# A change to a kernel

A Trainium2 kernel in raw Bass. Each change is traced through the code before it is run; then its result is given, and at the end why.

## The inputs

From the reference program:

~~~python
kernel_name = 'mk_decoder_postln_d2_seqx_r2_49fa31'
~~~

The reference program's inputs, by name, type and shape:

~~~text
x: float32 [2, 2048, 512]
ctx_1024: float32 [2, 77, 512]
L0_attn_A: float32 [512, 16, 16]
L0_attn_Bp: float32 [512, 16]
L0_attn_Cp: float32 [512, 16]
L0_attn_Dp: float32 [512]
L0_attn_Wg: float32 [512, 512]
L0_attn_bg: float32 [512]
L0_attn_gamma: float32 [512]
L0_attn_beta: float32 [512]
L0_xattn_Wk: float32 [512, 512]
L0_xattn_Wv: float32 [512, 512]
L0_xattn_bv: float32 [512]
L0_xattn_Wq: float32 [512, 512]
L0_xattn_bq: float32 [512]
L0_xattn_Wo: float32 [512, 512]
L0_xattn_bo: float32 [512]
L0_ffn_w_gate: float32 [1536, 512]
L0_ffn_w_up: float32 [1536, 512]
L0_ffn_w_down: float32 [512, 1536]
L1_attn_in_proj_w: float32 [2048, 512]
L1_attn_conv_w: float32 [1024, 1, 4]
L1_attn_conv_b: float32 [1024]
L1_attn_x_proj_w: float32 [33, 1024]
L1_attn_dt_proj_w: float32 [1024, 1]
L1_attn_dt_proj_b: float32 [1024]
L1_attn_A_log: float32 [16]
L1_attn_D: float32 [1024]
L1_attn_out_proj_w: float32 [512, 1024]
L1_attn_ln_g: float32 [1024]
L1_attn_ln_b: float32 [1024]
L1_xattn_Wq: float32 [512, 512]
L1_xattn_bq: float32 [512]
L1_xattn_Wk: float32 [512, 512]
L1_xattn_bk: float32 [512]
L1_xattn_Wv: float32 [512, 512]
L1_xattn_bv: float32 [512]
L1_xattn_Wo: float32 [512, 512]
L1_xattn_bo: float32 [512]
L1_ffn_rhs: float32 [512, 512]
~~~

## The kernel

This version passes the check below. Parts that the changes do not touch are left out, as marked.

~~~python
from contextlib import ExitStack
import numpy as np
import concourse.bass as bass
from concourse import mybir
ALU = mybir.AluOpType
ACT = mybir.ActivationFunctionType
AX = mybir.AxisListType
F32 = mybir.dt.float32
BF16 = mybir.dt.bfloat16
I16 = mybir.dt.int16
B, L, D = 2, 2048, 512
T = B * L
P = 128
KD = D // P
LC = 77
N0 = 16
CH = 8
G = D // CH
TAU = 16
# ... lines 20 to 23 left out
HID = 1536
HB_ = HID // P
MAGIC = 12582912.0
LV = 7
Q16 = 32767.0
TB = 512
# ... lines 30 to 35 left out
        engines = [nc.gpsimd, nc.vector, nc.scalar, nc.tensor, nc.sync]
        for i, sem in enumerate(self.sems):
# ... lines 38 to 43 left out
    def sb(self, name, shape, dt=F32):
        return self.ctx.enter_context(self.nc.sbuf_tensor(f"{self.stage}_{name}", shape, dt))
    def ps(self, name, shape, dt=F32):
        return self.ctx.enter_context(self.nc.psum_tensor(f"{self.stage}_{name}", shape, dt))
    def sem(self, name, free=0):
        self.sems.append(self.nc.alloc_semaphore(name=f"{self.stage}_{name}"))
        if free:
            self.free[self.sems[-1].name] = free
        return self.sems[-1]
# ... lines 53 to 57 left out
def front_stage(nc, x_t, wg_t, bg, xgp, ac_pk, b_pk, dp_pk, e0, mask, ident, keep, hp_d, ctx_t, cw, ffn_w, ffn_t):
# ... lines 59 to 66 left out
    WIDE = 128
    NC = B * LC
    WT = 12
    with ExitStack() as ctx:
# ... lines 71 to 75 left out
        acin, bin_, dp = s.sb("acin", [P, G, 17]), s.sb("bin", [P, G]), s.sb("dp", [P, G])
# ... lines 77 to 80 left out
        r1, r2 = r[:, :, :, 0:16], r[:, :, :, 16:16 + WIDE]
# ... lines 82 to 221 left out
        def _(pe):
# ... lines 223 to 234 left out
            def turn_weights(j, o):
                n = j // 3
                pe.wait_ge(f3, 1 + n + 1)
                for k in range(4):
                    cols = slice((j % 3 * 4 + k) * P, (j % 3 * 4 + k + 1) * P)
# ... lines 240 to 303 left out
        def _(act):
# ... lines 305 to 322 left out
            def store_weights(j, o):
# ... lines 324 to 329 left out
                if n < 8:
                    rows = dst[:, :, (n % 4 * 3 + q) * P:(n % 4 * 3 + q + 1) * P]
                else:
                    rows = dst[:, 4 * q:4 * q + 4, n % 4 * P:(n % 4 + 1) * P]
                act.dma_start(rows, wt[:, 4 * q:4 * q + 4]).then_inc(fst[q], 16)
# ... lines 335 to 380 left out
        def _(dve):
            dve.wait_ge(cst, 1 + 16 * 6)
            def product(t):
                nb, e = t // KD, t % KD
                p = nb // 2
                dve.wait_ge(gated, 1 + t + 1)
                dve.wait_ge(x_in[nb % 2], 1 + nb // 2 * 16 + 16)
                if p >= 2:
                    dve.wait_ge(stored, 1 + 16 * KD * (p - 1))
                o = xg[:, p % 2, e, :, nb % 2 * 32:(nb % 2 + 1) * 32]
                nc.vector.tensor_tensor(o, x[:, nb % 2, e].rearrange("p (j t) -> p t j", t=TAU),
                                        pg[:, t % 2].rearrange("p (j t) -> p t j", t=TAU), ALU.mult).then_inc(prod, 1)
            def evict(i, m, u):
# ... lines 394 to 397 left out
                if n:
                    nc.vector.tensor_copy(r1[:, u, :, 16 - 2 * n:16 - n], ps1[:, u, :, 0:n])
                    nc.vector.tensor_copy(r2[:, u, :, 16 + n:16 + 2 * n], ps2[:, u, :, 16:16 + n])
                if m == 4:
                    nc.vector.tensor_copy(r2[:, u, :, 32:33], ps2[:, u, :, 16:17])
                if m == HM:
                    nc.vector.scalar_tensor_tensor(out=h[:, groups(i, u)], in0=ps1[:, u, :, 0], scalar=e0s[:, 0:1], in1=dp[:, groups(i, u)],
# ... lines 405 to 407 left out
                nc.vector.tensor_copy(r2[:, u, :, 0:16], ps2[:, u, :, 0:16]).then_inc(ev[u], 1)
# ... lines 409 to 413 left out
            def quantise(n, part):
# ... lines 415 to 427 left out
                elif part == 3:
                    dve.wait_ge(f1, 1 + n + 1)
                    nc.vector.tensor_scalar(wf[:, b], wf[:, b], MAGIC, MAGIC, ALU.add, ALU.subtract).then_inc(f2, 1)
# ... lines 431 to 433 left out
            for c, (i, m, u) in enumerate(STEPS):
                if c >= NS:
                    evict(*STEPS[c - NS])
                    if c % EVERY == 1 and c > EVERY:
                        product(c // EVERY - 1)
# ... lines 439 to 443 left out
            product(TILES - 1)
def ssm_stage(nc, xgp, keep, hp_d, ygp):
# ... lines 446 to 450 left out
    with ExitStack() as ctx:
# ... lines 452 to 461 left out
        S = s.sb("S", [P, 2, GB, CW])
# ... lines 463 to 474 left out
        def groups(i, u):
            return slice((2 * i + u) * GB, (2 * i + u + 1) * GB)
# ... lines 477 to 615 left out
NU = 4
class Norms:
    def __init__(self, s, name, parts=1):
        self.parts = parts
        self.st = s.sb(name + "_st", [P, NU, parts, 6])
# ... lines 621 to 623 left out
        self.stats, self.seen, self.aggr, self.root, self.rstd = [
            s.sem(f"{name}_{n}") for n in ("stats", "seen", "aggr", "root", "rstd")]
    def mean_rstd(self, nc, dve, i):
        dve.wait_ge(self.stats, 1 + i * NU + NU)
        dve.sem_inc(self.seen)
        for u in range(NU):
            nc.vector.bn_aggr(self.mv[:, u], self.st[:, u]).then_inc(self.aggr, 1)
# ... lines 631 to 636 left out
    def apply(self, nc, out, src, u):
        return nc.vector.tensor_scalar(out, src, self.mv[:, u, 0:1], self.rs[:, u:u + 1], ALU.subtract, ALU.mult)
def attn0_stage(nc, ygp, x_d, gamma, beta, bo, ident, keep, x2_d, ffn_t, hand):
    SC = float(D) ** -0.5
    NB = T // P // NU
# ... lines 642 to 645 left out
    with ExitStack() as ctx:
# ... lines 647 to 659 left out
        r2, x2 = s.sb("r2", [P, 2, NU, D]), s.sb("x2", [P, NU, D])
        am, am1 = s.sb("am", [P, T // P]), s.sb("am1", [P, 1])
        amr, xsc = s.sb("amr", [1, 1]), s.sb("xsc", [P, 1])
        st, mv = s.sb("st", [P, 3, NU, 6]), s.sb("mv", [P, 3, NU, 2])
# ... lines 664 to 673 left out
        sc, mxo, nmo, ex, rpo, prn, ptr, pte, vo, res, x2ok, amo = [s.sem(n) for n in (
            "sc", "mxo", "nmo", "ex", "rpo", "prn", "ptr", "pte", "vo", "res", "x2ok", "amo")]
        stats, aggr, root, rstd, mrs = [s.sem(n) for n in ("stats", "aggr", "root", "rstd", "mrs")]
        s.start()
        block = ctx.enter_context(nc.Block())
        xr = x_d.rearrange("(b j t) d -> b t j d", b=B, t=TAU)
# ... lines 680 to 687 left out
        def used(it):
            k = norms(it)
            return slice(k[0], k[-1] + 1)
        @block.sync
        def _(sp):
# ... lines 693 to 695 left out
            def load_x(n):
                for u in range(NU):
                    sp.dma_start(x[:, n % 2, u], xr[n // PB, n % PB * NU + u]).then_inc(xin[n % 2], 16)
# ... lines 699 to 707 left out
            def load_weights(c):
                w, h = (1, 0)[c // 3], slice(c % 3 * TB, (c % 3 + 1) * TB)
# ... lines 710 to 749 left out
        def _(pe):
# ... lines 751 to 759 left out
            def turn_x1(m):
                pe.wait_ge(res, 1 + max(m - 1, 0) * NU)
# ... lines 762 to 768 left out
            def scores(m):
                pe.wait_ge(ex, 1 + m * NU)
                keys = slice(m // PB * LC, (m // PB + 1) * LC)
# ... lines 772 to 778 left out
            def attend(m):
# ... lines 780 to 785 left out
                for u in range(NU):
                    if u > 1:
                        pe.wait_ge(res, 1 + m * NU + u - 1)
# ... lines 789 to 809 left out
        def _(act):
            act.wait_ge(set_, 4)
            for it in range(ITS):
                n, c, m, d = batch(it, 0), batch(it, 2), batch(it, 3), batch(it, LAG[X2])
                if m is not None:
                    act.wait_ge(nmo, 1 + m + 1)
                    act.wait_ge(ptr, 1 + m)
                    for u in range(NU):
                        nc.scalar.activation(pr[:, u], sps[:, u * LC:(u + 1) * LC], ACT.Exp, bias=nm[:, u:u + 1], scale=SC, accum_out=sm[:, u:u + 1]).then_inc(ex, 1)
# ... lines 819 to 823 left out
                if it == ITS - 1:
                    for u in range(NU):
# ... lines 826 to 830 left out
                        nc.scalar.activation(x2[:, u], r2[:, d % 2, u], ACT.Identity, bias=mr[:, X2, u:u + 1], scale=rs[:, X2, u:u + 1]).then_inc(x2ok, 1)
# ... lines 832 to 841 left out
                if n is not None:
                    act.wait_ge(sums, 1 + max(n - 1, 0) * NU)
                    for u in range(NU):
                        nc.scalar.activation(a[:, n % 2, u], yps[:, u], ACT.Identity, bias=mr[:, A, u:u + 1], scale=rs[:, A, u:u + 1]).then_inc(aok, 1)
                if d is not None:
                    act.wait_ge(stored, 1 + d * NU * 16)
                    act.wait_ge(amo, 1 + d * NU)
                    for u in range(NU):
                        nc.scalar.activation(x2[:, u], r2[:, d % 2, u], ACT.Identity, bias=mr[:, X2, u:u + 1], scale=rs[:, X2, u:u + 1]).then_inc(x2ok, 1)
        @block.vector
        def _(dve):
            done = 0
            for it in range(ITS - 1):
# ... lines 855 to 860 left out
                if n is not None:
                    for u in range(NU):
                        dve.wait_ge(ytr, 1 + n * NU + u + 1)
                        nc.vector.bn_stats(st[:, A, u], yps[:, u]).then_inc(stats, 1)
                if b is not None:
# ... lines 866 to 869 left out
                    for u in range(NU):
                        dve.wait_ge(sums, 1 + b * NU + u + 1)
                        nc.vector.bn_stats(st[:, X1, u], a[:, b % 2, u]).then_inc(stats, 1)
                if d is not None:
                    for u in range(NU):
                        dve.wait_ge(res, 1 + d * NU + u + 1)
                        nc.vector.bn_stats(st[:, X2, u], r2[:, d % 2, u]).then_inc(stats, 1)
                for k in norms(it):
                    for u in range(NU):
                        done += 1
                        dve.wait_ge(stats, 1 + done)
                        nc.vector.bn_aggr(mv[:, k, u], st[:, k, u]).then_inc(aggr, 1)
# ... lines 882 to 895 left out
                if b is not None:
                    for u in range(NU):
                        nc.vector.tensor_scalar(x1[:, b % 4, u], a[:, b % 2, u], mv[:, X1, u, 0:1], rs[:, X1, u:u + 1],
                                                ALU.subtract, ALU.mult).then_inc(x1ok, 1)
                for u in range(NU):
                    if m is not None:
                        dve.wait_ge(vo, 1 + m * NU + u + 1)
                        nc.vector.tensor_tensor(r2[:, m % 2, u], big[:, u % 2], x1[:, m % 4, u], ALU.add).then_inc(res, 1)
# ... lines 904 to 906 left out
                    if m == NB - 1:
                        dve.wait_ge(res, 1 + m * NU + u + 1)
                        nc.vector.bn_stats(st[:, X2, u], r2[:, m % 2, u]).then_inc(stats, 1)
                        done += 1
                        dve.wait_ge(stats, 1 + done)
                        dve.wait_ge(root, 1 + it + 1)
                        nc.vector.bn_aggr(mv[:, X2, u], st[:, X2, u]).then_inc(aggr, 1)
# ... lines 914 to 936 left out
class Scale:
    def __init__(self, s, name, keep):
        self.c, self.r, self.t = [s.sb(f"{name}_{k}", [P, 1]) for k in "crt"]
        self.s, self.mul = keep
# ... lines 941 to 950 left out
    def dve_chain(self, nc, dve, unit=None):
# ... lines 952 to 956 left out
        nc.vector.reciprocal(self.mul, self.s).then_inc(self.chain, 1)
        dve.wait_ge(self.chain, 4)
        if unit is not None:
            nc.vector.tensor_scalar(self.mul, self.mul, unit, None, ALU.mult).then_inc(self.chain, 1)
            dve.wait_ge(self.chain, 5)
        nc.vector.sem_inc(self.ok)
CW_ = 2048
NT_ = HB_ * T // CW_
def ffn_stage(nc, R0, downT, ffn_t, hand, x2_d, up_d, gate_d, g2_d, x3_d):
    NB = T // TB
    NG = NB * HB_
    NO, NZ, NC_ = 6, 3, 6
    AHEAD, NPC = 5, 3
    HP = HB_ // NPC
    with ExitStack() as ctx:
        s = Scope(nc, ctx, "ff")
        idn, scx, R1, x = hand["idn"], hand["scx"], hand["w"], hand["x"]
        xs_s, xs_mul = scx[:, 0:1], scx[:, 1:2]
        gs, us, s2, os_ = [Scale(s, n, (scx[:, 2 * i:2 * i + 1], scx[:, 2 * i + 1:2 * i + 2])) for i, n in enumerate(("gs", "us", "s2", "os"), 1)]
# ... lines 976 to 981 stand in the diff
        z = s.sb("z", [P, NZ, CW_])
        ps = s.ps("ps", [P, 8, TB])
        nn = Norms(s, "nn")
        po = ps.rearrange("p (v b) t -> p v (b t)", v=2)
        xt = R0.rearrange("p (n k t) -> p n k t", k=KD, t=TB)
        gv = R1[:, KD * HID:KD * HID + 2 * CW_].rearrange("p (w t) -> p w t", w=2)
        upT, gateT = [R1[:, i * KD * HID:(i + 1) * KD * HID].rearrange("p (k h) -> p k h", k=KD) for i in range(2)]
# ... lines 989 to 998 stand in the diff
        dnl = s.sem("dnl")
        cgi, czi = [[s.sem(f"{n}{b}") for b in range(NC_)] for n in ("cgi", "czi")]
        dgi, dzi = [[s.sem(f"{n}{v}") for v in range(2)] for n in ("dgi", "dzi")]
        s.start()
        block = ctx.enter_context(nc.Block())
        xr, yr = [d.rearrange("(n a p) d -> n p a d", a=4, p=P) for d in (x2_d, x3_d)]
        gate_v, up_v, g2_v = [d.rearrange("(h p) (c t) -> h c p t", p=P, t=CW_) for d in (gate_d, up_d, g2_d)]
        up_b, g2_b = [d.rearrange("(h p) t -> p h t", p=P) for d in (up_d, g2_d)]
# ... lines 1007 to 1011 left out
        def rest():
            return range(first(NT_), 2 * NG)
        def source(m):
            return m % HB_, m // HB_
# ... lines 1016 to 1020 left out
        def held(m):
            return chained(m) >= NT_ - NZ
# ... lines 1023 to 1037 left out
        def _(sp):
            def load_x(n):
                sp.wait_ge(trd, 1 + n * KD)
                sp.dma_start(x[:], xr[n]).then_inc(xin, 16)
            def store_tile(t):
                n, h = t % NG // HB_, t % HB_
                dst = gate_d if t < NG else up_d
                sp.wait_ge(mxd, 1 + t + 1)
                sp.dma_start(dst[h * P:(h + 1) * P, n * TB:(n + 1) * TB], o[:, t % NO]).then_inc(st[t % NO], 16)
# ... lines 1047 to 1052 left out
            sp.dma_start(downT[:], ffn_t[2]).then_inc(dnl, 16)
            for n in range(NB):
                if n + 2 < NB:
                    load_x(n + 2)
                for h in range(HB_):
                    store_tile(n * HB_ + h)
            for r in range(NO):
                sp.wait_ge(st[r], 1 + NG // NO * 16)
# ... lines 1061 to 1075 left out
            def early_up(m, used):
                k = NG + 3 * HB_ + m
                sp.wait_ge(mm, 1 + used)
                sp.wait_ge(st[k % NO], 1 + (k // NO + 1) * 16)
                load_up(m)
            def block_done(n):
                return NG + (n + 1) * HB_
            for i in range(NT_):
# ... lines 1084 to 1102 left out
                if i + 3 < NT_:
# ... lines 1104 to 1107 left out
                    store_tile(j)
            early_g2(1, NG)
            early_up(1, NG)
            for t in rest():
                store_tile(t)
            early_g2(5, block_done(7))
            for r in range(NZ):
# ... lines 1115 to 1143 stand in the diff
            nc.gpsimd.memset(eps[:], EPS).then_inc(mset, 1)
            gs.pool_part(nc, pool)
            for i in range(NT_):
                pool.wait_ge(sg, 1 + i + 1)
                nc.gpsimd.tensor_scalar(z[:, i % NZ], z[:, i % NZ], 65536.0, MAGIC, ALU.mult, ALU.add).then_inc(b1, 1)
            s2.pool_part(nc, pool)
            us.pool_part(nc, pool)
            pool.wait_ge(us.ok, 2)
            def round_up(n):
# ... lines 1153 to 1162 stand in the diff
                for k in range(KD):
                    j = n * KD + k
                    pe.wait_ge(qb, 1 + (n + 2 if n else k // 2 + 1))
                    pe.wait_ge(tev, 1 + max(j - 1, 0))
                    for a in range(4):
                        last = nc.tensor.transpose(ps[:, j % 2, a * P:(a + 1) * P], x[:, a, k * P:(k + 1) * P], idn[:])
                    last.then_inc(trd, 1)
            def project(t):
                n, h = t % NG // HB_, t % HB_
# ... lines 1172 to 1179 left out
            for n in range(NB):
                for h in range(HB_):
                    project(n * HB_ + h)
# ... lines 1183 to 1185 left out
                project(t)
            pe.wait_ge(ev, 1 + 2 * NG)
            pe.wait_ge(dnl, 17)
            for p in range(NPC):
                pe.wait_ge(r2, 1 + p + 1)
                for u in range(NU):
                    for k in range(p * HP, (p + 1) * HP):
# ... lines 1193 to 1207 stand in the diff
            def copy_xt(n):
                for k in range(KD):
                    j = n * KD + k
                    act.wait_ge(trd, 1 + j + 1)
                    nc.scalar.copy(xt[:, n, k], ps[:, j % 2]).then_inc(tev, 1)
            def keep_tile(t):
                act.wait_ge(mm, 1 + t + 1)
                act.wait_ge(st[t % NO], 1 + t // NO * 16)
                nc.scalar.activation(o[:, t % NO], ps[:, 2 + t % 6], ACT.Copy, scale=xs_s).then_inc(ev, 1)
# ... lines 1217 to 1219 left out
            def sigmoid(i):
                act.wait_ge(a2, 1 + i + 1)
                act.wait_ge(gst[i % NZ], 1 + i // NZ * 16)
                nc.scalar.activation(z[:, i % NZ], chain(i), ACT.Sigmoid, scale=gs.s).then_inc(sg, 1)
            copy_xt(0)
            for n in range(NB):
                for h in range(HB_):
                    keep_tile(n * HB_ + h)
# ... lines 1228 to 1231 left out
            for i in range(NT_):
                t = tiles(i)
                keep_tile(t[0])
                if i + 1 < NT_:
                    less_magic(i + 1)
                keep_tile(t[1])
                if i + 1 < NT_:
# ... lines 1239 to 1241 left out
            def abs_gate(m):
                if held(m):
                    act.wait_ge(gst[chained(m) % NZ], 1 + NT_ // NZ * 16)
                else:
                    act.wait_ge(cgi[buf(m)], 1 + gates(m))
                nc.scalar.activation(whole(gate_at(m)), gate_at(m), ACT.Abs, scale=s2.mul).then_inc(c2, 1)
            def abs_up(m):
                act.wait_ge(czi[buf(m)], 1 + ups(m))
                nc.scalar.activation(whole(up_at(m)), up_at(m), ACT.Abs, scale=us.mul).then_inc(c4, 1)
            def less_magic_block(n):
                v = n % 2
                act.wait_ge(d1, 1 + n + 1)
                nc.scalar.activation(gd[v], gd[v], ACT.Identity, bias=magic[:]).then_inc(d2, 1)
# ... lines 1255 to 1257 left out
                    act.wait_ge(s2.ok, 2)
                if q >= 3:
                    abs_gate(q - 3)
            act.wait_ge(us.ok, 2)
            for m in range(NT_):
                if m >= AHEAD:
                    abs_gate(m)
# ... lines 1265 to 1276 stand in the diff
            def round_first():
                for h in range(2):
                    v = x[:, :, h * 2 * P:(h + 1) * 2 * P]
                    nc.vector.tensor_scalar(v, v, xs_mul, MAGIC, ALU.mult, ALU.add).then_inc(qa, 1)
                    dve.wait_ge(qa, 1 + h + 1)
                    nc.vector.tensor_scalar(v, v, MAGIC, None, ALU.subtract).then_inc(qb, 1)
            def round_x(n):
                dve.wait_ge(xin, 1 + n * 16)
                nc.vector.tensor_scalar(x[:], x[:], xs_mul, MAGIC, ALU.mult, ALU.add).then_inc(qa, 1)
                dve.wait_ge(qa, 1 + n + 2)
                nc.vector.tensor_scalar(x[:], x[:], MAGIC, None, ALU.subtract).then_inc(qb, 1)
# ... lines 1288 to 1291 left out
            def round_gate(i):
                dve.wait_ge(gin[i % 3], 1 + (i // 3 + 1) * 16)
                nc.vector.tensor_scalar(chain(i), chain(i), gs.mul, MAGIC, ALU.mult, ALU.add).then_inc(a1, 1)
            def round_sigmoid(i):
                dve.wait_ge(b1, 1 + i + 1)
                nc.vector.tensor_scalar(z[:, i % NZ], z[:, i % NZ], MAGIC, 65535.0, ALU.subtract, ALU.min).then_inc(b2, 1)
# ... lines 1298 to 1304 left out
            for n in range(NB):
                for h in range(HB_):
                    largest(n * HB_ + h)
# ... lines 1308 to 1313 left out
            for i in range(NT_):
                t = tiles(i)
                largest(t[0])
                if i + 1 < NT_:
# ... lines 1318 to 1325 left out
            def largest_o(m):
                dve.wait_ge(c2, 1 + m + 1)
                dve.wait_ge(c4, 1 + m + 1)
                if m > 1:
                    dve.wait_ge(cmx, 1 + m - 1)
                nc.vector.tensor_tensor_reduce(out=po[:, m % 2], in0=whole(up_at(m)), in1=whole(gate_at(m)), scale=1.0, scalar=0.0, op0=ALU.mult, op1=ALU.max,
                                               accum_out=amo[:, m:m + 1]).then_inc(cmx, 1)
            nc.vector.tensor_scalar(unit[:, 0:1], gs.s, 2.0 ** -16, None, ALU.mult).then_inc(un, 1)
            for q, t in enumerate(rest()):
                largest(t)
                if q == 0:
                    dve.wait_ge(un, 2)
                    dve.wait_ge(gm, 1 + NT_)
                    s2.dve_part(nc, dve, am2[:], unit[:, 0:1])
            dve.wait_ge(mxd, 1 + 2 * NG)
            us.dve_part(nc, dve, amu[:])
            dve.wait_ge(s2.ok, 2)
            dve.wait_ge(us.ok, 2)
            nc.vector.tensor_scalar(unit[:, 1:2], s2.s, us.s, None, ALU.mult).then_inc(un, 1)
            def round_g2_block(n):
# ... lines 1346 to 1377 stand in the diff
                    round_g2_block(0)
# ... lines 1379 to 1397 stand in the diff
    with ExitStack() as ctx:
        s = Scope(nc, ctx, "ffn")
        R, downT = s.sb("R", [P, KD * T]), s.sb("downT", [P, HB_, D])
        up_d, gate_d, g2_d = [dram(nc, f"ffn_{n}", [HID, T]) for n in ("up_d", "gate_d", "g2_d")]
        ffn_stage(nc, R, downT, ffn_t, hand, x2_d, up_d, gate_d, g2_d, x3_d)
DI = 1024
CB = DI // P
NS = 16
NX = 2 * NS + 1
def inner_stage(nc, x3_d, ident, win_t, conv_w, conv_b, xp_t, dtw, dtb, a_log, sel_b, keepA, flag, u_d, dt_d, w_d, xd_d, xt_d):
    NB = T // TB
    with ExitStack() as ctx:
# ... lines 1410 to 1433 left out
        ps = s.ps("ps", [P, 2, TB])
# ... lines 1435 to 1439 left out
        ln, ds, dtk, wk, xr_, umd, xst, xts = [s.sem(n) for n in ("ln", "ds", "dtk", "wk", "xr", "umd", "xst", "xts")]
# ... lines 1441 to 1447 left out
        xr = x3_d.rearrange("(n a p) d -> n p a d", a=4, p=P)
# ... lines 1449 to 1459 left out
        def _(sp):
            sp.dma_start(x[:], xr[0]).then_inc(xin, 16)
            sp.dma_start(idn[:], ident).then_inc(idl, 16)
            for h in range(2):
                cols = slice(h * DI // 2, (h + 1) * DI // 2)
                sp.dma_start(win[:, :, cols], win_t.rearrange("(k p) e -> p k e", p=P)[:, :, cols]).then_inc(wnl[h], 16)
            for t, v in ((cw, conv_w), (cb, conv_b), (al, a_log), (xp, xp_t), (wd, dtw), (bd, dtb), (isb, sel_b)):
                sp.dma_start(t[:], v).then_inc(cst, 16)
            for n in range(NB + 2):
                m, l = n - 1, n - 2
                cols, back, last = [slice(i * TB, (i + 1) * TB) for i in (n, m, l)]
                if n < NB:
                    sp.wait_ge(rev, 1 + n * RG + KD)
                    sp.dma_start(xt_v[:, :, cols], xt[:]).then_inc(xts, 16)
                    if n + 1 < NB:
                        sp.wait_ge(rmm, 1 + n * RG + KD)
                        sp.dma_start(x[:], xr[n + 1]).then_inc(xin, 16)
# ... lines 1477 to 1557 left out
        def _(act):
# ... lines 1559 to 1581 left out
            def exps(m, cs):
                act.wait_ge(pdm, 1 + m + 1)
                for c in cs:
                    act.wait_ge(pt1, 1 + max(m - 1, 0) * CB + (c + 1 if m else 0))
                    nc.scalar.activation(E[:, c], px[:], ACT.Abs, scale=wd[:, c:c + 1], bias=bd[:, c:c + 1]).then_inc(ab, 1)
                for c in cs:
                    act.wait_ge(wst[m % 2][c], 1 + m // 2 * 16)
                    nc.scalar.activation(V[:, m % 2, c], px[:], ACT.Relu, scale=wd[:, c:c + 1], bias=bd[:, c:c + 1]).then_inc(rl, 1)
                for c in cs:
                    act.wait_ge(ab, 1 + m * CB + c + 1)
                    nc.scalar.activation(E[:, c], E[:, c], ACT.Exp, scale=-1.0).then_inc(ex, 1)
# ... lines 1593 to 1641 left out
        def _(pool):
# ... lines 1643 to 1652 left out
            def lost(m, c):
                pool.wait_ge(*after(m, c, w1, w1v))
                nc.gpsimd.tensor_tensor(E[:, c], E[:, c], Wm[:, m % 2, c], ALU.subtract).then_inc(r0, 1)
# ... lines 1656 to 1681 left out
        def _(dve):
# ... lines 1683 to 1708 left out
            def largest_u(m, h):
                cs = slice(h * (CB // 2), (h + 1) * (CB // 2))
                dve.wait_ge(uok, 1 + m * CB + CB)
                nc.vector.tensor_reduce(mxu[:, m, cs], u[:, m % 2, cs], AX.X, ALU.max, apply_absolute_value=True).then_inc(umd, 1)
            def dts(m, cs):
                for c in cs:
# ... lines 1715 to 1717 left out
                    nc.vector.tensor_tensor(lb[:, i % LB], lb[:, i % LB], V[:, m % 2, c], ALU.add).then_inc(ds, 1)
                for c in cs:
                    i = m * CB + c
                    dve.wait_ge(ds, 1 + i + 1)
# ... lines 1722 to 1773 left out
            def softplus(m, c):
# ... lines 1775 to 1781 left out
                nc.vector.tensor_tensor(E[:, c], E[:, c], Wm[:, m % 2, c], ALU.subtract).then_inc(r0v, 1)
# ... lines 1783 to 1829 left out
TC = 1024
# ... lines 1831 to 1833 left out
def scan_stage(nc, keepA, flag, ident, win_t, dt_d, w_d, xd_d, xt_d, y_d, z_d):
# ... lines 1835 to 1844 left out
    with ExitStack() as ctx:
# ... lines 1846 to 1863 left out
        cst, f3, ex, db, sn, cd, yev, yst, zm, zev, zst, seen, crd, ctm, ctk, tc = [
            s.sem(n) for n in ("cst", "f3", "ex", "db", "sn", "cd", "yev", "yst", "zm", "zev", "zst", "seen", "crd", "ctm", "ctk", "tc")]
# ... lines 1866 to 1899 left out
        def added(k):
            j, n = divmod(k, NS)
            at = {m: (m + (LAG_PE if on_pe(m) else LAG_POOL if on_pool(m) else LAG_OWN), on_pe(m), on_pool(m)) for m in range(NS)}
            return j * NS + sum(at[m] <= at[n] for m in range(NS))
# ... lines 1904 to 1915 left out
        def _(sp):
            sp.dma_start(idn[:], ident).then_inc(cst, 16)
            def load_dt_w(j):
                i, c = divmod(j, CB)
                cols = slice(i * TC, (i + 1) * TC)
                sp.dma_start(dt[:, j % 2], dt_d[c * P:(c + 1) * P, cols]).then_inc(din[j % 2], 16)
                sp.dma_start(w[:, j % 2], w_d[c * P:(c + 1) * P, cols]).then_inc(din[j % 2], 16)
            def load_b_c(i, n):
                cols = slice(i * TC, (i + 1) * TC)
                sp.dma_start(Bm[:, n], xd_d[1 + n:2 + n, cols].partition_broadcast(P)).then_inc(bb[n], 16)
                if not on_pe(n):
                    sp.dma_start(Cm[:, ci(n)], xd_d[1 + NS + n:2 + NS + n, cols].partition_broadcast(P)).then_inc(cc[ci(n)], 16)
            def load_rows(i):
                sp.dma_start(cr[:], xd_d[1 + NS:1 + 2 * NS, i * TC:(i + 1) * TC]).then_inc(crd, 16)
# ... lines 1930 to 1935 left out
            load_rows(0)
# ... lines 1937 to 1942 left out
            for k in range(NU_):
# ... lines 1944 to 1949 left out
                if n == 0 and c == CB - 2 and i + 1 < NCH:
                    sp.wait_ge(ctm, 1 + (i + 1) * TQ)
                    load_rows(i + 1)
# ... lines 1953 to 1970 left out
        def _(pool):
# ... lines 1972 to 1979 left out
            def outputs(k):
# ... lines 1981 to 1983 left out
                pool.wait_ge(mm, 1 + NS + (added(same_z(k)) if same_z(k) >= 0 else 0))
# ... lines 1985 to 1990 left out
        def _(act):
            def decay(k):
# ... lines 1993 to 1997 left out
                nc.scalar.activation(A[:, k % 2], dt[:, j % 2], ACT.Exp, scale=keepA[:, n:n + 1]).then_inc(ex, 1)
# ... lines 1999 to 2013 left out
            def turn(k, h):
                i, _, n = place(k)
                act.wait_ge(te, 1 + 2 * NE + turned(k) * 2 + h + 1)
                if turned(k) > 1:
                    act.wait_ge(mm, 1 + NS + added(turned_before(k)))
                act.wait_ge(ctk, 1 + i + 1)
                for b in range(TQ // 2):
                    q = h * (TQ // 2) + b
                    nc.scalar.activation(hT[:, turned(k) % 2, q], tp[:, b * P:(b + 1) * P], ACT.Copy, scale=ct[:, i % 2, q, n:n + 1]).then_inc(tc, 1)
            def store(j):
                i, c = divmod(j, CB)
                act.wait_ge(mm, 1 + NS + (j + 1) * NS)
                act.wait_ge(yst, 1 + j * 16)
                nc.scalar.copy(yo[:], yp[:]).then_inc(yev, 1)
                act.wait_ge(yev, 1 + j + 1)
                act.dma_start(y_d[c * P:(c + 1) * P, i * TC:(i + 1) * TC], yo[:]).then_inc(yst, 16)
# ... lines 2030 to 2055 left out
        def _(pe):
            pe.wait_ge(cst, 17)
            def rows(i, k):
# ... lines 2059 to 2178 left out
def outer_stage(nc, ln_g, ln_b, skip, wout_t, y_d, u_d, z_d, x3_d, x4_d, hand, ident, wq, bq, bo):
    with ExitStack() as ctx:
# ... lines 2181 to 2192 left out
        nn = Norms(s, "nn")
# ... lines 2194 to 2196 left out
        q["res"] = s.sem("res", free=NU)
        s.start()
        block = ctx.enter_context(nc.Block())
        NB = T // TB
        yv, uv, zv = [d.rearrange("(c p) t -> p c t", p=P) for d in (y_d, u_d, z_d)]
        xr = x3_d.rearrange("(n a p) d -> n p a d", a=NU, p=P)
# ... lines 2203 to 2367 left out
        def _(dve):
# ... lines 2369 to 2388 left out
                    nc.vector.tensor_tensor(x[:, v, a], po[:, a], x[:, v, a], ALU.add).then_inc(q["res"], 1)
            def norm(m, v):
                for a in range(NU):
                    stats(m, v, a)
                nn.mean_rstd(nc, dve, m)
                apply(m, v)
            def stats(m, v, a):
                dve.wait_ge(q["res"], 1 + NU + m * NU + a + 1)
                nc.vector.bn_stats(nn.st[:, a, 0], x[:, v, a]).then_inc(nn.stats, 1)
            def apply(m, v):
                for a in range(NU):
                    dve.wait_ge(q["st"], 1 + m * 16)
                    nn.apply(nc, o[:, a], x[:, v, a], a).then_inc(q["ook"], 1)
# ... lines 2402 to 2421 left out
NH, HD = 16, 32
HB4 = P // HD
def final_stage(nc, x4_d, hand, wo_, rhs_t, keep, out_d):
    SC = 1.0 / float(np.sqrt(np.float32(HD)))
    HK = HB4 * LC
    NB = T // TB
    NX_ = 3
    with ExitStack() as ctx:
# ... lines 2430 to 2447 left out
        st, mv = s.sb("st", [P, 2, NU, 6]), s.sb("mv", [P, 2, NU, 2])
# ... lines 2449 to 2458 left out
        om, res, stats, aggr, root, rsd, x5ok, la, lb, lc, qa, qk = [s.sem(n) for n in (
# ... lines 2460 to 2466 left out
        xr = x4_d.rearrange("(n a p) d -> n p a d", a=NU, p=P)
# ... lines 2468 to 2704 left out
        def _(dve):
            dve.wait_ge(zero, 2)
            for g in range(HB4):
                rows = slice(g * HD, (g + 1) * HD)
# ... lines 2709 to 2893 left out
def build(nc, x_d, x_t, ctx_t, w, ident, mask, e0, sel, out_d):
    with ExitStack() as ctx:
        sb = lambda n, sh: ctx.enter_context(nc.sbuf_tensor("keep_" + n, sh, F32))
# ... lines 2897 to 2903 left out
        with ExitStack() as late:
            with ExitStack() as att:
# ... lines 2906 to 2914 left out
                hand = {n: late.enter_context(nc.sbuf_tensor("hand_" + n, sh, F32, side="right")) for n, sh in (
# ... lines 2916 to 2921 left out
        last = {n: sb("fi_" + n, sh) for n, sh in (("idn", [P, P]), ("wq", [P, KD, D]), ("bq", [P, KD]), ("bo", [P, D]), ("x", [P, 3, NU, D]))}
# ... lines 2923 to 2967 left out
~~~

## The check

Each version is built for the chip and then run in the instruction-level simulator with its race detector on. The run must end, and the outputs must be finite and agree with the reference within bounds. A version can fail by a data race, a semaphore race, a deadlock, NaN or inf, wrong values, a read of memory that it has not written, or a refusal by the build. The simulator fills memory that was never written with NaN and refuses most reads of bytes that still belong to an earlier tile.

## Change 1, to the kernel above

~~~diff
--- before.py
+++ after.py
@@ -976,6 +976,7 @@
         unit = s.sb("unit", [P, 2])
         amg, amu = s.sb("amg", [P, NG]), s.sb("amu", [P, NG])
         am2, amo = s.sb("am2", [P, NT_]), s.sb("amo", [P, NT_])
+        nos = s.sb("nos", [P, 1])
         magic, eps = s.sb("magic", [P, 1]), s.sb("eps", [P, 1])
         o = s.sb("o", [P, NO, TB])
         g = s.sb("g", [P, 2, CW_])
@@ -989,10 +990,16 @@
         xp = R0.rearrange("p (b w t) -> p b w t", b=4, w=2)
         zd, gd = [[r[:, i * HB_ * TB:(i + 1) * HB_ * TB].rearrange("p (h t) -> p h t", h=HB_) for r in (R1, R0)] for i in range(2)]
         y = o[:, 0:NU]
+        HD_, HK = D // 2, HB_ // 2
+        rows = [x[:], g[:, 0].rearrange("p (a d) -> p a d", a=4)]
+        osum = [[r[:, HB_ * TB + 4 * j * 3 * P:HB_ * TB + 4 * (j + 1) * 3 * P].rearrange("p (k w t) -> p k w t", k=HK, w=2) for j in range(4)] for r in (R1, R0)]
+        dsum = [z.rearrange("p v t -> p (v t)")[:, j * HK * HD_:(j + 1) * HK * HD_].rearrange("p (k c) -> p k c", k=HK) for j in range(4)]
+        dp_, ds_, dr_, dq_, xa, os4, dt4, ng = [s.sem(n) for n in ("dp", "ds", "dr", "dq", "xa", "os4", "dt4", "ng")]
+        rin = [s.sem("rin0"), s.sem("rin1")]
         xin, qa, qb, trd, tev, mm, ev, mxd, mset = [s.sem(n) for n in ("xin", "qa", "qb", "trd", "tev", "mm", "ev", "mxd", "mset")]
         a1, a2, sg, b1, b2, pr, gm, un = [s.sem(n) for n in ("a1", "a2", "sg", "b1", "b2", "pr", "gm", "un")]
         c2, c4, cmx = [s.sem(n) for n in ("c2", "c4", "cmx")]
-        d1, d2, d3, dpr, r1, r2, dmm, res, rin, yok, yst = [s.sem(n) for n in ("d1", "d2", "d3", "dpr", "r1", "r2", "dmm", "res", "rin", "yok", "yst")]
+        d1, d2, d3, dpr, r1, r2, dmm, res, yok, yst = [s.sem(n) for n in ("d1", "d2", "d3", "dpr", "r1", "r2", "dmm", "res", "yok", "yst")]
         st = [s.sem(f"st{n}") for n in range(NO)]
         gin = [s.sem(f"gin{n}") for n in range(3)]
         gst = [s.sem(f"gst{n}") for n in range(NZ)]
@@ -1115,29 +1122,37 @@
                 sp.wait_ge(gst[r], 1 + NT_ // NZ * 16)
             for r in range(NO):
                 sp.wait_ge(st[r], 1 + 2 * NG // NO * 16)
-            def load_block(n):
-                v, cols = n % 2, slice(n * TB, (n + 1) * TB)
-                sp.dma_start(gd[v], g2_b[:, :, cols]).then_inc(dgi[v], 16)
-                sp.dma_start(zd[v], up_b[:, :, cols]).then_inc(dzi[v], 16)
+            def load_block_g2(n):
+                sp.dma_start(gd[n % 2], g2_b[:, :, n * TB:(n + 1) * TB]).then_inc(dgi[n % 2], 16)
+            def load_block_up(n):
+                sp.dma_start(zd[n % 2], up_b[:, :, n * TB:(n + 1) * TB]).then_inc(dzi[n % 2], 16)
+            def load_rows(n):
+                sp.dma_start(rows[n % 2], xr[n]).then_inc(rin[n % 2], 16)
             for m in range(6, NT_):
                 sp.wait_ge(cmx, 1 + m - 4 + 1)
                 if not held(m):
                     load_g2(m)
                 load_up(m)
                 if m == NT_ - 5:
-                    load_block(0)
-            sp.dma_start(x[:], xr[0]).then_inc(rin, 16)
-            for n in range(1, NB):
-                if n == 1:
-                    sp.wait_ge(cmx, 1 + NT_)
-                if n > 1:
-                    sp.wait_ge(dmm, 1 + (n - 1) * NU)
-                load_block(n)
-                if n > 1:
-                    sp.wait_ge(yok, 1 + (n - 1) * NU)
-                    sp.dma_start(x[:], xr[n - 1]).then_inc(rin, 16)
-            sp.wait_ge(yok, 1 + (NB - 1) * NU)
-            sp.dma_start(x[:], xr[NB - 1]).then_inc(rin, 16)
+                    load_block_g2(0)
+                    load_block_up(0)
+            load_rows(0)
+            sp.wait_ge(cmx, 1 + NT_)
+            load_block_g2(1)
+            load_block_up(1)
+            load_rows(1)
+            sp.wait_ge(dmm, 1 + NU)
+            load_block_g2(2)
+            load_block_up(2)
+            sp.wait_ge(yok, 1 + NU)
+            load_rows(2)
+            for n in range(3, NB):
+                sp.wait_ge(dr_, 1 + n - 2)
+                load_block_up(n)
+                sp.wait_ge(dq_, 1 + 2 * (n - 2))
+                load_block_g2(n)
+                sp.wait_ge(yok, 1 + (n - 1) * NU)
+                load_rows(n)
         @block.gpsimd
         def _(pool):
             nc.gpsimd.memset(magic[:], -MAGIC).then_inc(mset, 1)
@@ -1153,10 +1168,41 @@
                 v = n % 2
                 pool.wait_ge(dzi[v], 1 + (n // 2 + 1) * 16)
                 nc.gpsimd.tensor_scalar(zd[v], zd[v], us.mul, MAGIC, ALU.mult, ALU.add).then_inc(d3, 1)
+            def down_sums():
+                b11, b12 = downT[:, 0:HK, 0:HD_], downT[:, 0:HK, HD_:D]
+                b21, b22 = downT[:, HK:HB_, 0:HD_], downT[:, HK:HB_, HD_:D]
+                t1, t2, t3, t4 = dsum
+                pool.wait_ge(dnl, 17)
+                pool.wait_ge(cmx, 1 + NT_)
+                nc.gpsimd.tensor_tensor(t1, b12, b11, ALU.subtract).then_inc(dt4, 1)
+                nc.gpsimd.tensor_tensor(t3, b22, b12, ALU.subtract).then_inc(dt4, 1)
+                pool.wait_ge(dt4, 1 + 1)
+                nc.gpsimd.tensor_tensor(t2, b22, t1, ALU.subtract).then_inc(dt4, 1)
+                pool.wait_ge(dt4, 1 + 3)
+                nc.gpsimd.tensor_tensor(t4, t2, b21, ALU.subtract).then_inc(dt4, 1)
+            def row_sums(n):
+                v = zd[n % 2].rearrange("p k (w i t) -> p k w i t", w=2, i=2)
+                a11, a12 = v[:, 0:HK, :, 0], v[:, HK:HB_, :, 0]
+                a21, a22 = v[:, 0:HK, :, 1], v[:, HK:HB_, :, 1]
+                s1, s2_, s3, s4 = osum[n % 2]
+                c = 4 * (n - 1)
+                pool.wait_ge(r2, 1 + NPC + n)
+                nc.gpsimd.tensor_tensor(s1, a21, a22, ALU.add).then_inc(os4, 1)
+                pool.wait_ge(os4, 1 + c + 1)
+                nc.gpsimd.tensor_tensor(s2_, s1, a11, ALU.subtract).then_inc(os4, 1)
+                nc.gpsimd.tensor_tensor(s3, a11, a21, ALU.subtract).then_inc(os4, 1)
+                pool.wait_ge(os4, 1 + c + 2)
+                nc.gpsimd.tensor_tensor(s4, a12, s2_, ALU.subtract).then_inc(os4, 1)
             round_up(0)
             os_.pool_part(nc, pool)
-            for n in range(1, NB):
-                round_up(n)
+            round_up(1)
+            down_sums()
+            row_sums(1)
+            round_up(2)
+            for n in range(2, NB):
+                if n + 1 < NB:
+                    round_up(n + 1)
+                row_sums(n)
         @block.tensor
         def _(pe):
             def transposes(n):
@@ -1193,15 +1239,41 @@
                         last = nc.tensor.matmul(ps[:, u], zd[0][:, k, u * P:(u + 1) * P], downT[:, k], start=(k == 0), stop=(k == HB_ - 1))
                     if p == NPC - 1:
                         last.then_inc(dmm, 1)
+            def rows_of(n, i, j):
+                v = zd[n % 2].rearrange("p k (w i t) -> p k w i t", w=2, i=2)
+                return v[:, HK * j:HK * (j + 1), :, i]
+            def down_of(i, j):
+                return downT[:, HK * i:HK * (i + 1), HD_ * j:HD_ * (j + 1)]
+            def row_sum(n, j):
+                pe.wait_ge(os4, 1 + 4 * (n - 1) + j + 1)
+                return osum[n % 2][j]
+            def down_sum(j):
+                pe.wait_ge(dt4, 1 + 4)
+                return dsum[j]
+            def down(n, b, a, m, onto, done):
+                for w in range(2):
+                    for k in range(HK):
+                        last = nc.tensor.matmul(ps[:, n % 2 * NU + b, w * HD_:(w + 1) * HD_], a[:, k, w], m[:, k],
+                                                start=(w == 0 and k == 0 and not onto), stop=(w == 1 and k == HK - 1), skip_group_check=onto)
+                last.then_inc(done, 1)
+            def added(n, q):
+                pe.wait_ge(xa, 1 + 8 * (n - 1) + q)
             for n in range(1, NB):
-                v = n % 2
                 pe.wait_ge(r2, 1 + NPC + n)
-                for u in range(NU):
-                    if n > 1:
-                        pe.wait_ge(res, 1 + (n - 2) * NU + u + 1)
-                    for k in range(HB_):
-                        last = nc.tensor.matmul(ps[:, v * NU + u], zd[v][:, k, u * P:(u + 1) * P], downT[:, k], start=(k == 0), stop=(k == HB_ - 1))
-                    last.then_inc(dmm, 1)
+                if n == 2:
+                    pe.wait_ge(res, 1 + NU)
+                if n > 2:
+                    added(n - 2, 8)
+                down(n, 0, rows_of(n, 0, 0), down_of(0, 0), False, dp_)
+                down(n, 1, rows_of(n, 0, 1), down_of(1, 0), False, ds_)
+                down(n, 2, rows_of(n, 1, 1), down_sum(3), False, dr_)
+                added(n, 1)
+                down(n, 0, row_sum(n, 1), down_sum(1), True, dp_)
+                down(n, 3, row_sum(n, 0), down_sum(0), False, dq_)
+                added(n, 4)
+                down(n, 0, row_sum(n, 2), down_sum(2), True, dp_)
+                added(n, 5)
+                down(n, 3, row_sum(n, 3), down_of(1, 1), True, dq_)
         @block.scalar
         def _(act):
             act.wait_ge(mset, 3)
@@ -1265,12 +1337,13 @@
                 abs_up(m)
                 if m == NT_ - 5:
                     less_magic_block(0)
+            less_magic_block(1)
             for n in range(NB):
-                if n + 1 < NB:
-                    less_magic_block(n + 1)
                 nn.take_root(nc, act, n, eps[:])
                 act.wait_ge(yok, 1 + n * NU + NU)
                 act.dma_start(yr[n], y[:]).then_inc(yst, 16)
+                if n + 2 < NB:
+                    less_magic_block(n + 2)
             act.wait_ge(yst, 1 + NB * 16)
         @block.vector
         def _(dve):
@@ -1346,32 +1419,53 @@
                 v = n % 2
                 dve.wait_ge(dgi[v], 1 + (n // 2 + 1) * 16)
                 nc.vector.tensor_scalar(gd[v], gd[v], s2.mul, MAGIC, ALU.mult, ALU.add).then_inc(d1, 1)
-            def product(n, p=None):
-                v, o_ = n % 2, zd[n % 2] if p is None else zd[0][:, p * HP:(p + 1) * HP]
-                gq = gd[v] if p is None else gd[0][:, p * HP:(p + 1) * HP]
+            def product_part(n, p, parts):
+                k = slice(p * HB_ // parts, (p + 1) * HB_ // parts)
+                o_, gq = zd[n % 2][:, k], gd[n % 2][:, k]
                 dve.wait_ge(d2, 1 + n + 1)
                 dve.wait_ge(d3, 1 + n + 1)
                 nc.vector.scalar_tensor_tensor(out=o_, in0=o_, scalar=MAGIC, in1=gq, op0=ALU.subtract, op1=ALU.mult).then_inc(dpr, 1)
-            def round_o(n, p=None):
-                o_ = zd[n % 2] if p is None else zd[0][:, p * HP:(p + 1) * HP]
-                k = NPC + n if p is None else p + 1
-                dve.wait_ge(dpr, 1 + k)
+            def round_o_first(p):
+                o_ = zd[0][:, p * HP:(p + 1) * HP]
+                dve.wait_ge(dpr, 1 + p + 1)
                 nc.vector.tensor_scalar(o_, o_, os_.mul, MAGIC, ALU.mult, ALU.add).then_inc(r1, 1)
-                dve.wait_ge(r1, 1 + k)
+                dve.wait_ge(r1, 1 + p + 1)
                 nc.vector.tensor_scalar(o_, o_, MAGIC, None, ALU.subtract).then_inc(r2, 1)
-            def finish(n):
-                v = n % 2
-                dve.wait_ge(rin, 1 + n * 16 + 16)
-                for u in range(NU):
-                    dve.wait_ge(dmm, 1 + n * NU + u + 1)
-                    nc.vector.scalar_tensor_tensor(out=x[:, u], in0=ps[:, v * NU + u], scalar=os_.s, in1=x[:, u], op0=ALU.mult, op1=ALU.add).then_inc(res, 1)
-                for u in range(NU):
-                    dve.wait_ge(res, 1 + n * NU + u + 1)
-                    nc.vector.bn_stats(nn.st[:, u, 0], x[:, u]).then_inc(nn.stats, 1)
+            def scale_o(n):
+                dve.wait_ge(dpr, 1 + NPC + 2 * n)
+                nc.vector.tensor_scalar(zd[n % 2], zd[n % 2], os_.mul, MAGIC, ALU.mult, ALU.add).then_inc(r1, 1)
+            def round_o(n):
+                dve.wait_ge(r1, 1 + NPC + n)
+                nc.vector.tensor_scalar(zd[n % 2], zd[n % 2], MAGIC, None, ALU.subtract).then_inc(r2, 1)
+            def norm(n):
                 nn.mean_rstd(nc, dve, n)
                 for u in range(NU):
                     dve.wait_ge(yst, 1 + n * 16)
-                    nn.apply(nc, y[:, u], x[:, u], u).then_inc(yok, 1)
+                    nn.apply(nc, y[:, u], rows[n % 2][:, u], u).then_inc(yok, 1)
+            def finish_first():
+                dve.wait_ge(rin[0], 17)
+                for u in range(NU):
+                    dve.wait_ge(dmm, 1 + u + 1)
+                    nc.vector.scalar_tensor_tensor(out=x[:, u], in0=ps[:, u], scalar=os_.s, in1=x[:, u], op0=ALU.mult, op1=ALU.add).then_inc(res, 1)
+                for u in range(NU):
+                    dve.wait_ge(res, 1 + u + 1)
+                    nc.vector.bn_stats(nn.st[:, u, 0], x[:, u]).then_inc(nn.stats, 1)
+                norm(0)
+            def add_rows(n, q):
+                i, j, b, scale, sem, count = (
+                    (0, 0, 0, os_.s, dp_, 3 * n - 2), (0, 0, 1, os_.s, ds_, n), (1, 0, 2, nos[:], dr_, n), (0, 1, 0, os_.s, dp_, 3 * n - 1),
+                    (1, 1, 3, os_.s, dq_, 2 * n - 1), (1, 0, 0, os_.s, dp_, 3 * n), (1, 1, 0, os_.s, dp_, 3 * n), (0, 1, 3, os_.s, dq_, 2 * n))[q]
+                v = rows[n % 2].rearrange("p (w i) (j c) -> p w i j c", i=2, j=2)[:, :, i, j]
+                dve.wait_ge(sem, 1 + count)
+                dve.wait_ge(xa, 1 + 8 * (n - 1) + (0, 1, 0, 0, 0, 3, 5, 4)[q])
+                nc.vector.scalar_tensor_tensor(out=v, in0=ps[:, n % 2 * NU + b].rearrange("p (w c) -> p w c", w=2), scalar=scale, in1=v,
+                                               op0=ALU.mult, op1=ALU.add).then_inc(xa, 1)
+            def finish(n):
+                add_rows(n, 7)
+                for u in range(NU):
+                    dve.wait_ge(xa, 1 + 8 * n)
+                    nc.vector.bn_stats(nn.st[:, u, 0], rows[n % 2][:, u]).then_inc(nn.stats, 1)
+                norm(n)
             for m in range(NT_):
                 largest_o(m)
                 if m == NT_ - 5:
@@ -1379,19 +1473,44 @@
             dve.wait_ge(cmx, 1 + NT_)
             dve.wait_ge(un, 3)
             os_.dve_column(nc, dve, amo[:])
-            product(0, 0)
+            product_part(0, 0, NPC)
             os_.dve_part(nc, dve, None, unit[:, 1:2])
             dve.wait_ge(os_.ok, 2)
-            round_o(0, 0)
+            round_o_first(0)
             for p in range(1, NPC):
-                product(0, p)
-                round_o(0, p)
-            for n in range(NB):
-                if n + 1 < NB:
+                product_part(0, p, NPC)
+                round_o_first(p)
+            nc.vector.tensor_scalar(nos[:], os_.s, -1.0, None, ALU.mult).then_inc(ng, 1)
+            dve.wait_ge(ng, 2)
+            round_g2_block(1)
+            product_part(1, 0, 2)
+            product_part(1, 1, 2)
+            scale_o(1)
+            round_o(1)
+            finish_first()
+            for n in range(1, NB):
+                more = n + 1 < NB
+                if n > 1:
+                    finish(n - 1)
+                dve.wait_ge(rin[n % 2], 1 + (n // 2 + 1) * 16)
+                add_rows(n, 0)
+                if more:
                     round_g2_block(n + 1)
-                    product(n + 1)
+                add_rows(n, 1)
+                add_rows(n, 2)
+                if more:
+                    product_part(n + 1, 0, 2)
+                add_rows(n, 3)
+                if more:
+                    product_part(n + 1, 1, 2)
+                add_rows(n, 4)
+                if more:
+                    scale_o(n + 1)
+                add_rows(n, 5)
+                add_rows(n, 6)
+                if more:
                     round_o(n + 1)
-                finish(n)
+            finish(NB - 1)
 def dram(nc, name, shape, dt=F32):
     return nc.dram_tensor(name, shape, dt, kind="Internal").ap()
 def ffn_layer(nc, ffn_t, hand, x2_d, x3_d):
~~~

### Trace

1. The diff, hunk by hunk.
 - Tiles: `nos` is added, 4 bytes per partition.
 - Views and semaphores: `rows` (x and `g[:, 0]`), `osum` in R1/R0, `dsum` in z; semaphores dp, ds, dr, dq, xa, os4, dt4, ng, rin0 and rin1.
 - Sync: the block loads are split into `load_block_g2`, `load_block_up` and `load_rows`, with new waits on dr_, dq_ and yok.
 - Pool: `down_sums` and `row_sums(n)`.
 - PE: blocks 1 to 7 use seven half products in banks `n % 2 * 4 + 0..3`.
 - Scalar: `less_magic_block` is issued later.
 - Vector: products in two parts, `add_rows` q=0..7, `finish_first` and `finish`.
 - Vector main: the new order of those calls.

2. Is the algebra right? With S1=A21+A22, S2=S1-A11, S3=A11-A21, S4=A12-S2 and T1=B12-B11, T2=B22-T1, T3=B22-B12, T4=T2-B21, the PE forms these:
 - bank 0: A11·B11, then +S2·T2, then +S3·T3
 - bank 1: A12·B21
 - bank 2: A22·T4
 - bank 3: S1·T1, then +S4·B22

 The q table gives C11=q0+q1, C21=-q2+q5, C12=q3+q7 and C22=q4+q6. These are the Winograd sums. `nos` = -os_.s is written and waited for (`ng` 2) before use. The values agree.

3. Do the views fit? HB_=12, TB=512, HK=6, HD_=256. zd = R1[0:6144] and R0[0:6144]; gd = [6144:12288] of each. osum piece j is 1536 words from 6144, ending at 12288, so osum[v] is exactly gd[v]. z holds 3·2048 = 6144 words = 4·6·256. `g[:, 0]` is 2048 = 4·512. All fit.

4. PSUM bits. `start` is set only at w=0, k=0 and not onto. The Trainium skill's PSUM page says that this clears the bits of the whole bank, so w=1, k=0 without start overwrites columns 256:512. The onto products find the bits set and add. `stop` comes only at w=1, k=5, and onto calls carry `skip_group_check`. No numerical fault appears here.

5. Bank reuse and reads between accumulations.
 - The second bank 0 product waits for `added(n, 1)`, after q0 has read; the third waits for `added(n, 4)`, after q3.
 - The second bank 3 product waits for `added(n, 5)`, after q4.
 - n=2 waits for `res` 1+4, and n=3 for xa 1+8·0+8 = 9, so all of block 1 has been read.
 - Vector's own chains: q1 waits for count 1, q5 for 3 (q2 done), q6 for 5 (q4 done), q7 for 4 (q3 done).

 The banks hold.

6. Do the dsum writes meet older uses of z? `pool.wait_ge(cmx, 1 + NT_)` follows every `largest_o`, which waited for c2, and the held `abs_gate` waited for gst. `dt4` orders T1→T2→T4. PE waits for dt4 5, and the first three PE products of block 1 include T4, so that is covered.

7. gd/osum reuse. `row_sums(n)` waits for r2 1+NPC+n, which follows both product parts through r1 and dpr. `load_block_g2(n)` for n=3 waits for dq_ 1+2. The second dq_ of block 1 comes after `row_sum(1, 3)`, which waited for os4 5. PE completes in order, so Pool's four sums and all PE reads of osum[1] have ended before gd[1] is overwritten. This closes.

8. zd reuse: who reads zd[1] for block 1? PE does, through `rows_of` in products 1 to 3. Pool also does, through `row_sums(1)`: S1 reads a21, a22; S2 reads a11; S3 reads a11, a21; S4 reads `a12 = v[:, HK:HB_, :, 0]`. The overwriter is Sync in the loop at n=3: `sp.wait_ge(dr_, 1 + n - 2)`, so dr_ ≥ 2, then `load_block_up(3)` writes all of zd[1].
 - What does dr_'s first increment prove? PE issued A11·B11, A12·B21 and A22·T4, having waited for r2 1+3+1 and `dt4` 5. `row_sum`, the only PE call that waits for os4, comes after dr_.
 - On Pool, `dt4` is completed by `down_sums()`, before `row_sums(1)` in program order. So dr_ says nothing about `row_sums(1)`.

9. Could another Sync wait supply the edge? Before n=3 Sync holds cmx 1+NT_, dmm 1+4 and yok 1+4. yok 5 is block 0's norm on Vector; its waits (rin0, dmm, res, the norm chain, yst) depend on neither os4 nor a later Pool instruction. `dq_` is waited only after `load_block_up(3)` has been issued. There is no Pool-to-Sync edge after T4 for this access.

10. The same at a middle trip, n=5: Sync waits for dr_ 1+3, PE's third product of block 3. PE had last waited for os4 for block 2 (count 8). Sync's yok 1+4·4, taken at n=4, is 1+12, covering blocks 0..2. Pool's `row_sums(3)` needs os4 counts 9 to 12, which nothing waits for before the load into zd[1]. At the last trip, n=7, `row_sums(5)` stands the same way. The gap recurs on every trip from n=3.

11. Is it more than formal? P4 is 12 matmuls of 256 columns after T4. `row_sums(1)` is four Pool operations of 1536 elements, and the skill's GPSIMD page gives about 2.6 cycles per element for two inputs, roughly 3.3 µs each. S4 reads a12 last, so the DMA can arrive while Pool still reads.

12. Deadlock in the new order, n=2. `round_up(3)` before `row_sums(2)` needs the load after dr_ of block 1 and yok of block 0, neither of which needs `row_sums(2)`. Vector's product for block 2 needs d2, and Scalar issues `less_magic_block(2)` after yok of block 0, which `finish_first` gives. Rows: `load_rows(3)` waits for yok 1+8, blocks 0 and 1; `finish(1)` is ahead of `add_rows(2, 0)`. No cycle appears.

13. Weighing: the algebra, the banks, the osum and row buffers and the progress order all hold. The one fault is Sync's DMA write of zd[n%2] after dr_, unordered with Pool's `row_sums(n - 2)` reads, first at n=3. The missing ordering is certain on every schedule, so a race detector should report it before any wrong value is compared. The forecast is a data race.

Verdict before the run: it fails with a data race (chance of passing: 5 in 100).

### Result

The version failed with a data race.

~~~text
RaceCondition: Single-core race (core 0)
WRITE(ffn_R) without proper synchronization with prior op READ(ffn_R) which is Pool instruction #457, but this WRITE is only synchronized with Pool instructions through #454. The current op is SDMA packets on HWDGE queue of SP (qSPDynamicHW) engines 0,1,2,3,4,5,6,7,8,9,10,11,12,13,14,15 (#542 on engine 0).
Prior Instruction I-9836 :  PL TensorTensor out=[dt.float32@ffn_R_set+9216:[[16384, 128], [1, 1536]]] in=[dt.float32@ffn_R_set:[[16384, 128], [256, 12], [1, 128]], dt.float32@ffn_R_set+128:[[16384, 128], [256, 12], [1, 128]]] op=AluOpType.subtract  update:S[ff_os4]++1
Current Instruction I-9730 :  SP DMACopy wait:S[ff_dr]>=2 out=[dt.float32@ffn_R_set:[[16384, 128], [512, 12], [1, 512]]] in=[dt.float32@ffn_up_d_set+1536:[[4096, 128], [524288, 12], [1, 512]]] queue=qSPDynamicHW mode=Copy oob_is_err=True cce_op=AluOpType.bypass single_packet=False ant_dge_precooked=True  update:S[ff_dzi1]+=16
~~~

## Trying a fix

Step 8 found this fault. The write is `load_block_up(3)`, released by `S[ff_dr]>=2`; the prior read is S3 of `row_sums(1)`, Pool #457, whose two inputs lie in `zd[1]`. Sync knows Pool only through #454. The load must also wait for `os4` at 1 + 4(n - 2), beside `dr_`, which still guards PE's reads.

~~~diff
--- before.py
+++ after.py
@@ -1149,4 +1149,5 @@
             for n in range(3, NB):
                 sp.wait_ge(dr_, 1 + n - 2)
+                sp.wait_ge(os4, 1 + 4 * (n - 2))
                 load_block_up(n)
                 sp.wait_ge(dq_, 1 + 2 * (n - 2))
~~~

`os4` reaches 5 only after all four sums of block 1, so every Pool read of `zd[n % 2]` precedes the load, on each trip from n=3. For n=4 the wait needs `row_sums(2)`, behind `round_up(3)`, whose load Sync issued one trip earlier, so no cycle arises. Later `os4` increments follow the counted ones on Pool, as they do for PE's existing waits. A second fault hidden by the first remains the main risk. Chance of passing: 83 in 100.

The patched version passed the check.

The pass confirms that the added `os4` wait closes the reported race and that the run ends without deadlock; the patched version was not run on a chip. It cures the fault by supplying the missing edge for all four sums. It gives up only the overlap of `load_block_up(n)` with any unfinished part of `row_sums(n - 2)`. The printed code shows no other place that needs the same mend.

## Why change 1 failed

A DMA that overwrites a buffer must be ordered, directly or through a chain of semaphore waits, after every compute engine's reads of it. Before the change, PE was the last reader of a block's `zd`, so Sync's wait on `dmm` was enough. The change gave Pool its own reads.

A chip has no other ordering here. The Trainium skill's overview calls unsynchronised concurrent access a real hazard, so the sums could be built from a later block's data. That was not run.

The trace in hindsight. Step 8 decided it, and step 9 excluded the remaining Sync waits. The pass of the patched version agrees, for the simulator, with the steps on the algebra, the banks and the progress order.

Step 10 has a false number: "Sync's yok 1+4·4, taken at n=4". The code gives `1 + (n - 1) * NU` = 1 + 3·4 = 13, which is the step's own "1+12". Its conclusion is unaffected.

Step 1 says that `less_magic_block` is issued later on Scalar. The loop is only rewritten: block 1 still comes before `take_root` of block 0, and block `n + 2` still comes between the store of block n and `take_root` of block `n + 1`. Scalar's order is unchanged, and the verdict does not rest on it. Step 1 also counts `yok` among Sync's new waits, but the removed loop already had `sp.wait_ge(yok, 1 + (n - 1) * NU)`.

The overlap in time that step 11 estimates was not measured.

To carry over. When a change gives a buffer a second reader on another engine, check that the waits guarding its next overwrite reach that reader too. Trace the semaphore back to what its incrementing engine had itself waited for at that point.
